# A change to a kernel

A Trainium2 kernel in raw Bass. Each change is traced through the code before it is run; then its result is given, and at the end why.

## The inputs

From the reference program:

~~~python
kernel_name = 'mk_gnn_resnorm_d4_gnn_r32_a03d55'
~~~

The reference program's inputs, by name, type and shape:

~~~text
x: float32 [3125, 64]
src: int32 [103125]
dst: int32 [103125]
edge_attr_64: float32 [103125, 64]
edge_weight: float32 [103125]
L0_gnn_W: float32 [64, 64]
L0_gnn_b: float32 [64]
L0_gnn_eps: float32 []
L1_gnn_qk_w: float32 [64, 64]
L1_gnn_qk_b: float32 [64]
L1_gnn_v_w: float32 [64, 64]
L1_gnn_v_b: float32 [64]
L1_gnn_o_w: float32 [64, 64]
L1_gnn_o_b: float32 [64]
L1_gnn_ln_g: float32 [64]
L1_gnn_ln_b: float32 [64]
L3_gnn_W_self: float32 [64, 64]
L3_gnn_b_self: float32 [64]
L3_gnn_W_self_high: float32 [64, 64]
L3_gnn_b_self_high: float32 [64]
L3_gnn_W_neigh: float32 [64, 64]
L3_gnn_b_neigh: float32 [64]
L3_gnn_W_neigh_high: float32 [64, 64]
L3_gnn_b_neigh_high: float32 [64]
L3_gnn_W_id: float32 [64, 64]
L3_gnn_b_id: float32 [64]
L3_gnn_w_att_low: float32 [1, 64]
L3_gnn_w_att_high: float32 [1, 64]
L3_gnn_w_att_mlp: float32 [1, 64]
L3_gnn_W_att: float32 [3, 3]
~~~

## The kernel

This version passes the check below. Parts that the changes do not touch are left out, as marked.

~~~python
from contextlib import ExitStack
import concourse.bass as bass
from concourse import mybir
P = 128
D = 64
NODES = 3125
EDGES = 103125
CHUNKS = -(-NODES // P)
NPAD = CHUNKS * P
LAST_NODES = NODES - (CHUNKS - 1) * P
FULL_TILES = EDGES // P
TILES = -(-EDGES // P)
TAIL_EDGES = EDGES - FULL_TILES * P
G = 8
GROUPS = -(-TILES // G)
LAST_TILES = TILES - (GROUPS - 1) * G
U = 4
ROUNDS = (GROUPS - 1) // U
# ... lines 19 to 24 left out
assert GROUPS == ROUNDS * U + 1 and TCOLS >= (GROUPS + 1) * G
GB = 9
WD = 42
# ... lines 28 to 43 left out
assert NG == BROUNDS * UB + 2 and NG % WB == 0 and NWB % WBUF == 0 and 3 * WD <= P
# ... lines 45 to 66 left out
def gnn_program(nc, ins, out):
    with ExitStack() as ctx:
        def sb(name, shape, dt=F32):
            return ctx.enter_context(nc.sbuf_tensor(name, shape, dt))
        def sem(name):
            return ctx.enter_context(nc.semaphore(name))
        qkv_table = nc.dram_tensor("qkv_table", [NPAD, 2 * D], F32, kind="Internal").ap()
        h0_table = nc.dram_tensor("h0_table", [NPAD, D], F32, kind="Internal").ap()
        h1_table = nc.dram_tensor("h1_table", [NPAD, D], F32, kind="Internal").ap()
        neigh_table = nc.dram_tensor("neigh_table", [NPAD, 2 * D], F32, kind="Internal").ap()
        weights_d = nc.dram_tensor("weight_matrix", [NG, P, CHUNKS * WD], F32, kind="Internal").ap()
# ... lines 78 to 114 left out
        idx = [sb(f"idx{k}", [P, max(G, GB)], I32) for k in range(U)]
        rows_g = ring(U, G, 2 * D + 1)
        attr = ring(U, G, D)
        msg = ring(U, G, D + 2)
        onehot = ring(U, G, P)
# ... lines 120 to 123 left out
        src_d, dst_d, w_d = ins["src"], ins["dst"], ins["edge_weight"]
# ... lines 125 to 136 left out
        def chained(dve, name):
            done, count = sem(f"{name}_chain"), [0]
            def link(instruction):
                count[0] += 1
                instruction.then_inc(done, 1)
                dve.wait_ge(done, count[0])
# ... lines 143 to 154 left out
        ld_edges, ld_w, ld_x, ld_base = sem("ld_edges"), sem("ld_w"), sem("ld_x"), sem("ld_base")
        cleared, consts, made = sem("cleared"), sem("consts"), sem("made")
        numbers_in, edges_t, edges_in, w_done, base0 = (sem("numbers_in"), sem("edges_t"), sem("edges_in"),
                                                        sem("w_done"), sem("base0"))
        counted = sem("counted")
        with ExitStack() as setup:
# ... lines 161 to 169 left out
            checks = setup_sb("checks", [1, 8])
# ... lines 171 to 175 left out
            with nc.Block() as block:
                @block.sync
                def _(sp):
# ... lines 179 to 185 left out
                    for n, (w, b) in enumerate(LINEAR):
                        sp.dma_start(w_stage[:, n, :], ins[w]).then_inc(ld_w, 16)
                        if b:
                            sp.dma_start(w_t[D:D + 1, n, :], ins[b].rearrange("(a d) -> a d", a=1)).then_inc(ld_w, 16)
                    full, last = node_rows(ins["x"])
# ... lines 191 to 195 left out
                def _(act):
# ... lines 197 to 208 left out
                    for n, name in enumerate(ROWS):
                        act.dma_start(rows[:, n, :], ins[name].partition_broadcast(P)).then_inc(ld_w, 16)
                    act.dma_start(w_att[:, :], ins["L3_gnn_W_att"].partition_broadcast(P)).then_inc(ld_w, 16)
                    act.dma_start(eps0[:, :], ins["L0_gnn_eps"].partition_broadcast(P)).then_inc(ld_w, 16)
# ... lines 213 to 232 left out
                def _(dve):
# ... lines 234 to 256 left out
                    dve.tensor_copy(src_idx[:, :], ps[:, PS_EDGE[0]:PS_EDGE[0] + TCOLS])
                    dve.tensor_scalar(src_c[:, :], ps[:, PS_EDGE[0]:PS_EDGE[0] + TCOLS], float(CENTRE), None,
                                      ALU.subtract).then_inc(edges_in, 1)
                    dve.wait_ge(edges_t, 2)
                    dve.tensor_copy(dst_g[:, :], ps[:, PS_EDGE[1]:PS_EDGE[1] + NG * GB]).then_inc(edges_in, 1)
                    dve.wait_ge(edges_t, 3)
                    link(dve.tensor_copy(weight[:, :], ps[:, PS_EDGE[2]:PS_EDGE[2] + TCOLS]))
                    link(dve.tensor_copy(w16[:, :], weight[:, :]))
                    link(dve.tensor_copy(w_hi[:, :], w16[:, :]))
                    link(dve.tensor_tensor(w_mid[:, :], weight[:, :], w_hi[:, :], ALU.subtract))
                    link(dve.tensor_scalar(w_mid[:, :], w_mid[:, :], MID, None, ALU.mult))
                    link(dve.tensor_reduce(wmax[:, 0:1], weight[:, :], AX_X, ALU.max))
                    link(dve.tensor_reduce(wmax[:, 1:2], weight[:, :], AX_X, ALU.min))
                    link(dve.tensor_scalar(wmax[:, 1:2], wmax[:, 1:2], -1.0, None, ALU.mult))
                    dve.tensor_tensor(wmax[:, 0:1], wmax[:, 0:1], wmax[:, 1:2], ALU.max).then_inc(edges_in, 1)
                    dve.wait_ge(ld_base, 5 * 16)
                    numbers, groups = firsts[0:1, 0:TILES], firsts[0:1, TILES:TILES + NG + 1]
                    link(dve.tensor_copy(numbers, first_dst[0:1, 0:TILES]))
                    dve.tensor_copy(groups, group_dst[0:1, 0:NG + 1]).then_inc(numbers_in, 1)
                    steps = stage_i[0:1, 0, :, :].rearrange("p b e -> p (b e)").bitcast(F32)
                    link(dve.tensor_tensor(steps[0:1, 0:TILES - 1], numbers[0:1, 1:TILES], numbers[0:1, 0:TILES - 1],
                                           ALU.subtract))
                    link(dve.tensor_reduce(checks[0:1, 0:1], steps[0:1, 0:TILES - 1], AX_X, ALU.min))
                    link(dve.tensor_scalar(checks[0:1, 4:5], checks[0:1, 0:1], 1.0, None, ALU.is_lt))
# ... lines 281 to 287 stand in the diff
                    link(dve.tensor_reduce(checks[0:1, 3:4], checks[0:1, 4:7], AX_X, ALU.max))
                    link(dve.tensor_copy(flag[:, :], checks[0:1, 3:4]))
                    group_cols = ps[:, PS_GROUP:PS_GROUP + NG].unsqueeze(2).broadcast_to([P, NG, GB])
                    by_group = dst_g[:, :].rearrange("p (g j) -> p g j", j=GB)
                    link(dve.tensor_tensor(by_group, by_group, group_cols, ALU.subtract))
                    link(dve.tensor_copy(dst_rel[:, :], ps[:, PS_EDGE[3]:PS_EDGE[3] + TCOLS]))
                    dve.wait_ge(w_done, 1)
                    dve.wait_ge(made, 3)
                    dve.tensor_copy(w_t[0:D, :, :], ps[0:D, PS_W:PS_W + 8 * D].rearrange("p (n d) -> p n d", d=D))
                    dve.tensor_copy(o_t[0:D, 0:D], ps[0:D, PS_W + BANK:PS_W + BANK + D])
                    link(dve.tensor_scalar(eps0_p1[:, :], eps0[:, :], 1.0, None, ALU.add))
                @block.tensor
                def _(pe):
                    def turn(n):
                        for b in range(TBLK):
                            t = pe.transpose(ps[:, PS_EDGE[n] + b * P:PS_EDGE[n] + (b + 1) * P],
                                             stage_f[:, n, b, :], ident[:, :])
                        t.then_inc(edges_t, 1)
                    pe.wait_ge(made, 1)
                    pe.wait_ge(numbers_in, 2)
                    turn(0)
                    turn(1)
                    turn(2)
                    pe.wait_ge(ld_w, LD_W)
# ... lines 312 to 325 left out
        def transpose_nodes(name):
            t_done, t_copied = sem(f"{name}_t_done"), sem(f"{name}_t_copied")
            banks = -(-CHUNKS // PER_BANK)
            with nc.Block() as block:
                @block.tensor
                def _(pe):
                    for c in range(CHUNKS):
                        t = pe.transpose(ps[0:D, c * P:(c + 1) * P], x[:, c, :], ident[:, :])
                        if c % PER_BANK == PER_BANK - 1 or c == CHUNKS - 1:
                            t.then_inc(t_done, 1)
                @block.scalar
                def _(act):
                    for b in range(banks):
                        end = min((b + 1) * BANK, NPAD)
                        act.wait_ge(t_done, b + 1)
                        nc.scalar.copy(x_t[0:D, b * BANK:end], ps[0:D, b * BANK:end]).then_inc(t_copied, 1)
                    act.wait_ge(t_copied, banks)
        pass_sems = {}
        def pass_sem(name):
            if name not in pass_sems:
                pass_sems[name] = sem(name)
            return pass_sems[name]
        def clear_pass_sems():
            with nc.Block() as block:
                @block.sync
                def _(sp):
# ... lines 352 to 359 stand in the diff
                pass_sem("general_staged"), pass_sem("general_mm_done"), pass_sem("general_onehot_in"), pass_sem("general_hot"),
                pass_sem("general_agg_free"), pass_sem("general_added"))
            summed, msg_in, relu_in = pass_sem("general_summed"), pass_sem("general_msg_in"), pass_sem("general_relu_in")
            out_rows = D + 2 if with_attr else width
            lhs = msg if with_attr else rows_g
            def window_sums(b):
                return ps[0:out_rows, (b % 2) * G * P:(b % 2 + 1) * G * P]
            with nc.Block() as block:
                @block.gpsimd
                def _(pool):
                    with when(pool, GENERAL):
                        def stage(g, k):
                            pool.tensor_copy(idx[k][:, 0:G], src_idx[:, bass.ds(g * G, G)]).then_inc(staged, 1)
                        def gather(g, k):
                            for j in range(G):
                                pool.indirect_dma_start(rows_g[:, k, j, 0:width], None, source,
                                                        bass.IndirectOffsetOnAxis(ap=idx[k][:, j:j + 1], axis=0)
                                                        ).then_inc(gathered[k], 16)
                        stage(0, 0)
                        with pool.Fori(0, ROUNDS) as r:
                            for k in range(U):
                                g = r * U + k
                                pool.wait_ge(mm_done, g + 1)
                                pool.wait_ge(staged, g + 1)
                                stage(g + 1, (k + 1) % U)
# ... lines 385 to 388 left out
                if with_attr:
                    @block.sync
                    def _(sp):
                        with when(sp, GENERAL):
                            by_tile = ins["edge_attr_64"][0:FULL_TILES * P, :].rearrange("(t p) d -> p t d", p=P)
                            with sp.Fori(0, ROUNDS) as r:
                                for k in range(U):
                                    g = r * U + k
# ... lines 397 to 400 left out
                            sp.dma_start(attr[0:TAIL_EDGES, 0, LAST_TILES - 1, :],
                                         ins["edge_attr_64"][FULL_TILES * P:EDGES, :]).then_inc(tail_in, 16)
                            sp.wait_ge(tail_in, 16)
                            sp.dma_start(attr[:, 0, 0:LAST_TILES - 1, :], by_tile[:, (GROUPS - 1) * G:FULL_TILES, :]
                                         ).then_inc(attr_in[0], 16)
                    @block.scalar
                    def _(act):
                        with when(act, GENERAL):
                            act.sem_inc(msg_in, U)
                            def relu_group(g, k):
                                act.wait_ge(summed, g + 1)
                                act.wait_ge(mm_done, g + 1)
                                nc.scalar.activation(msg[:, k, :, 0:D], attr[:, k, :, :], ACT.Relu).then_inc(relu_in, 1)
                                act.wait_ge(relu_in, g + 1)
                                nc.scalar.copy(msg[:, k, :, D + 1:D + 2],
                                               weight[:, bass.ds(g * G, G)].unsqueeze(2)).then_inc(msg_in, 1)
                            with act.Fori(0, ROUNDS) as r:
                                for k in range(U):
                                    relu_group(r * U + k, k)
                            relu_group(GROUPS - 1, 0)
                @block.tensor
                def _(pe):
                    with when(pe, GENERAL):
                        pe.sem_inc(mm_done, 3)
                        def products(g, k, r, tiles):
# ... lines 426 to 432 stand in the diff
                                mm = pe.matmul(window_sums(k)[:, j * P:(j + 1) * P], lhsT=lhs[:, k, j, 0:out_rows],
                                               rhs=onehot[:, k, j, :], start=True, stop=True)
                            mm.then_inc(mm_done, 1)
                        with pe.Fori(0, ROUNDS) as r:
                            for k in range(U):
                                products(r * U + k, k, r, G)
                        products(GROUPS - 1, 0, ROUNDS, LAST_TILES)
                @block.vector
                def _(dve):
                    with when(dve, GENERAL):
# ... lines 443 to 449 stand in the diff
                            dve.wait_ge(mm_done, g + 1)
                            hot_k = onehot[:, k, :, :]
                            eq = dve.tensor_tensor(hot_k, iota[:, :].unsqueeze(1).broadcast_to([P, G, P]),
                                                   dst_rel[:, bass.ds(g * G, G)].unsqueeze(2).broadcast_to([P, G, P]),
                                                   ALU.is_equal)
                            if weighted:
                                eq.then_inc(hot, 1)
                                dve.wait_ge(hot, g + 1)
                                dve.tensor_tensor(hot_k, hot_k,
                                                  weight[:, bass.ds(g * G, G)].unsqueeze(2).broadcast_to([P, G, P]),
                                                  ALU.mult).then_inc(onehot_in, 1)
                            else:
                                eq.then_inc(onehot_in, 1)
                        def accumulate(g, k, tiles):
                            _, bases = nc.values_load_multi_w_load_instructions(
                                first_dst[0:1, bass.ds(g * G, tiles)], engines=DVE_ONLY, min_val=0,
                                max_val=NODES - 1, skip_runtime_bounds_check_because=IN_RANGE)
                            dve.wait_ge(mm_done, g + 4)
                            for j in range(tiles):
                                window = agg[0:out_rows, bass.ds(bases[j], P)]
                                add = dve.tensor_tensor(window, window, window_sums(k)[:, j * P:(j + 1) * P], ALU.add)
                                if j < tiles - 1:
                                    add.then_inc(added, 1)
                                    dve.wait_ge(added, g * (G - 1) + (j + 1))
                            add.then_inc(agg_free, 1)
                            dve.wait_ge(agg_free, g + 3)
                        prepare(0, 0, 0)
                        with dve.Fori(0, ROUNDS) as r:
                            for k in range(U):
                                g = r * U + k
                                k1 = (k + 1) % U
# ... lines 481 to 488 stand in the diff
            t_done, src_t_in, s_done, clipped, exped, probs_in = (
                pass_sem("general_t_done"), pass_sem("general_src_t_in"), pass_sem("general_s_done"), pass_sem("general_clipped"),
                pass_sem("general_exped"), pass_sem("general_probs_in"))
            ps_t = ps[:, 0:G * P]
            ps_s = ps[:, G * P:2 * G * P]
            ps_o = ps[0:D + 1, 2 * G * P:3 * G * P]
            with nc.Block() as block:
                @block.gpsimd
                def _(pool):
                    with when(pool, GENERAL):
                        def stage(g, k):
                            pool.tensor_copy(idx[k][:, 0:G], src_idx[:, bass.ds(g * G, G)]).then_inc(staged, 1)
                        def gather(g, k):
                            for j in range(G):
                                pool.indirect_dma_start(rows_g[:, k, j, 0:2 * D], None, source,
                                                        bass.IndirectOffsetOnAxis(ap=idx[k][:, j:j + 1], axis=0)
                                                        ).then_inc(gathered[k], 16)
                        stage(0, 0)
                        with pool.Fori(0, ROUNDS) as r:
                            for k in range(U):
                                g = r * U + k
                                pool.wait_ge(mm_done, g + 1)
                                pool.wait_ge(staged, g + 1)
                                stage(g + 1, (k + 1) % U)
                                gather(g, k)
                        pool.wait_ge(mm_done, GROUPS)
                        pool.wait_ge(staged, GROUPS)
                        gather(GROUPS - 1, 0)
                @block.tensor
                def _(pe):
# ... lines 519 to 525 stand in the diff
                            t.then_inc(t_done, 1)
                        def score(g):
                            _, bases = nc.values_load_multi_w_load_instructions(
                                first_dst[0:1, bass.ds(g * G, G)], engines=PE_ONLY, min_val=0,
                                max_val=NODES - 1, skip_runtime_bounds_check_because=IN_RANGE)
                            pe.wait_ge(src_t_in, g + 2)
                            pe.wait_ge(clipped, g + 1)
                            for j in range(G):
                                mm = pe.matmul(ps_s[:, j * P:(j + 1) * P], lhsT=src_t[:, j, :],
                                               rhs=qk_t[0:D, bass.ds(bases[j], P)], start=True, stop=True)
                            mm.then_inc(s_done, 1)
                        def products(g, k, tiles):
                            pe.wait_ge(probs_in, g + 1)
                            pe.wait_ge(agg_free, g + 1)
                            for j in range(tiles):
                                mm = pe.matmul(ps_o[:, j * P:(j + 1) * P], lhsT=rows_g[:, k, j, D:2 * D + 1],
                                               rhs=probs[:, j, :], start=True, stop=True)
                            mm.then_inc(mm_done, 1)
                        turn(0, 0, 0)
                        score(0)
                        with pe.Fori(0, ROUNDS) as r:
                            for k in range(U):
                                g = r * U + k
                                turn(g + 1, (k + 1) % U, r + (k + 1) // U)
# ... lines 550 to 567 left out
                def _(dve):
                    with when(dve, GENERAL):
# ... lines 570 to 599 left out
                        with dve.Fori(0, ROUNDS) as r:
                            for k in range(U):
                                g = r * U + k
                                dve.wait_ge(probs_in, g + 1)
                                clip(g + 1, (k + 1) % U)
                                accumulate(g, G)
                                pick(g + 1, (k + 1) % U)
                        accumulate(GROUPS - 1, LAST_TILES)
        def ring_memsets():
            ones_in = sem("ones_in")
# ... lines 610 to 616 left out
        def build_pass():
            onehot_src = build_sb("onehot_src", [P, 2 * BT, NPAD], F16)
            hot_dst = build_sb("hot_dst", [P, 2, GB, WD])
            cols = build_sb("cols", [P, 2, GB, 3, WD], F16)
# ... lines 621 to 623 left out
            w_out = build_sb("w_out", [P, 2, CHUNKS, WD])
            gathered = [sem(f"b_gathered{k}") for k in range(2)]
            attr_in = [sem(f"b_attr_in{k}") for k in range(2)]
            stored = [sem(f"b_stored{k}") for k in range(2)]
            staged, summed, msg_in, tail_in, relu_in, ones_b = (
                sem("b_staged"), sem("b_summed"), sem("b_msg_in"), sem("b_tail_in"), sem("b_relu_in"), sem("b_ones"))
            hot_in, cols_in, source_in, block_done, half_done = (
                sem("b_hot_in"), sem("b_cols_in"), sem("b_source_in"), sem("b_block_done"), sem("b_half_done"))
            hi_in, moved, w_free, agg_mm, agg_in = (
                sem("b_hi_in"), sem("b_moved"), sem("b_w_free"), sem("b_agg_mm"), sem("b_agg_in"))
            HALVES = ((0, HALF), (HALF, CHUNKS))
            area = ps[:, 0:CHUNKS * P].rearrange("p (c n) -> p c n", n=P)
            ps_agg = ps[0:D + 2, 7 * BANK:7 * BANK + WD]
            def parity_count(r, k):
                return r * (UB // 2) + k // 2 + 1
            with nc.Block() as block:
                @block.gpsimd
                def _(pool):
                    with when(pool, USUAL):
# ... lines 643 to 645 left out
                        def gather(g, k, tiles=GB):
# ... lines 647 to 649 left out
                            for j in range(tiles):
                                pool.indirect_dma_start(rows_b[:, k % 2, j, :], None, ins["x"],
                                                        bass.IndirectOffsetOnAxis(ap=idx[k % UB][:, j:j + 1], axis=0)
                                                        ).then_inc(gathered[k % 2], 16)
                        def add(r, k, rows_now, tiles=GB):
                            pool.wait_ge(gathered[k % 2], rows_now)
# ... lines 656 to 668 left out
                def _(sp):
                    with when(sp, USUAL):
                        by_tile = ins["edge_attr_64"][0:FULL_TILES * P, :].rearrange("(t p) d -> p t d", p=P)
# ... lines 672 to 689 left out
                        sp.dma_start(attr_b[0:TAIL_EDGES, 1, LAST_GB - 1, :],
                                     ins["edge_attr_64"][FULL_TILES * P:EDGES, :]).then_inc(tail_in, 16)
# ... lines 692 to 697 left out
                def _(act):
                    with when(act, USUAL):
# ... lines 700 to 716 left out
                        def take_hi(g, k, half_at, blocks_at):
                            act.wait_ge(w_free, g + 1)
                            act.wait_ge(half_done, half_at)
                            for h, (c0, c1) in enumerate(HALVES):
                                if h:
                                    act.wait_ge(block_done, blocks_at)
                                nc.scalar.copy(w_out[:, k % 2, c0:c1, :], area[:, c0:c1, WD:2 * WD]).then_inc(hi_in, 1)
# ... lines 724 to 736 left out
                def _(pe):
                    with when(pe, USUAL):
                        pe.sem_inc(block_done, 6)
                        pe.sem_inc(agg_mm, 2)
                        def products(g, k, b, tiles, last):
# ... lines 742 to 744 left out
                            for h, (c0, c1) in enumerate(HALVES):
                                if b == 0:
                                    pe.wait_ge(moved, 2 * g + 1 + h)
                                for j in range(tiles):
                                    rhs = cols[:, k % 2, b * BT + j, :, :]
                                    for c in range(c0, c1):
                                        mm = pe.matmul(area[:, c, 0:3 * WD],
# ... lines 752 to 777 left out
                def _(dve):
                    with when(dve, USUAL):
# ... lines 780 to 783 left out
                        def destinations(g, k):
                            dve.tensor_tensor(hot_dst[:, k % 2, :, :], iota[:, 0:WD].unsqueeze(1).broadcast_to([P, GB, WD]),
                                              dst_g[:, bass.ds(g * GB, GB)].unsqueeze(2).broadcast_to([P, GB, WD]),
# ... lines 787 to 794 left out
                        def move(g, k, base):
                            for h, (c0, c1) in enumerate(HALVES):
                                dve.wait_ge(hi_in, 2 * g + 1 + h)
                                dve.wait_ge(moved, 2 * g + 2 + h)
                                window = adj[:, c0:c1, bass.ds(base, WD)]
                                dve.tensor_tensor(window, window, area[:, c0:c1, 0:WD], ALU.add)
                                dve.scalar_tensor_tensor(w_out[:, k % 2, c0:c1, :], area[:, c0:c1, 2 * WD:3 * WD],
                                                         1.0 / MID, w_out[:, k % 2, c0:c1, :], ALU.mult, ALU.add
                                                         ).then_inc(moved, 1)
                        def add_sums(g, base):
                            dve.wait_ge(agg_mm, g + 3)
                            window = agg[0:D + 2, bass.ds(base, WD)]
# ... lines 807 to 833 left out
        def dense_attention():
            SR = 5
            LAG = 3
            s_done, clipped, exped, probs_in, sum_mm, sum_in = (
                sem("d1_s_done"), sem("d1_clipped"), sem("d1_exped"), sem("d1_probs_in"), sem("d1_sum_mm"),
                sem("d1_sum_in"))
# ... lines 840 to 909 left out
        def dense_weighted(name, nodes):
            loaded = [sem(f"{name}_loaded{k}") for k in range(WBUF)]
            mm_done, added, free = sem(f"{name}_mm_done"), sem(f"{name}_added"), sem(f"{name}_free")
            with ExitStack() as scope:
                wm = scope.enter_context(nc.sbuf_tensor(f"{name}_wm", [P, WBUF, WB, CHUNKS, WD], F32))
                ps_w = [ps[0:D, n * BANK:n * BANK + WB * WD] for n in range(WBUF)]
                with nc.Block() as block:
# ... lines 917 to 927 left out
                    def _(pe):
                        with when(pe, USUAL):
                            pe.sem_inc(mm_done, WBUF)
                            with pe.Fori(0, NWB // WBUF) as r:
                                for k in range(WBUF):
# ... lines 933 to 935 left out
                                    for c in range(CHUNKS):
                                        mm = pe.matmul(ps_w[k].rearrange("p (g n) -> p g n", n=WD),
# ... lines 938 to 941 left out
                    def _(dve):
                        with when(dve, USUAL):
                            dve.sem_inc(free, WBUF)
                            dve.sem_inc(added, 1)
                            with dve.Fori(0, NWB // WBUF) as r:
                                for k in range(WBUF):
# ... lines 948 to 952 left out
                                    for j in range(WB):
                                        dve.wait_ge(added, n * WB + j + 1)
                                        window = agg[0:D, bass.ds(bases[j], WD)]
                                        dve.tensor_tensor(window, window, ps_w[k][:, j * WD:(j + 1) * WD], ALU.add
# ... lines 957 to 959 left out
        def dense_neighbours():
            CR = 5
            EVEN, ODD = (CHUNKS + 1) // 2, CHUNKS // 2
            counts_a, counts_v, mm_done, out_in = sem("d4_counts_a"), sem("d4_counts_v"), sem("d4_mm"), sem("d4_out")
# ... lines 964 to 998 left out
                                for c in range(CHUNKS):
                                    if c % 2 == 0:
                                        pe.wait_ge(counts_a, b * EVEN + c // 2 + 1)
                                    else:
                                        pe.wait_ge(counts_v, b * ODD + c // 2 + 1)
                                    pe.matmul(ps[:, 0:w], lhsT=table[:, c, :], rhs=cf[:, c % CR, 0:w],
                                              start=(c == 0), stop=(c == CHUNKS - 1)).then_inc(mm_done, 1)
                            with pe.Fori(0, NDB) as b:
                                dests(b, DB)
                            dests(NDB, NPAD - NDB * DB)
        def layer_norm(dve, link, into, of, sqrt_in, sqrt_out, n, eps=LN_EPS):
            mean, var, rstd = stat[:, 1, :], stat[:, 2, :], stat[:, 3, :]
            link(dve.tensor_reduce(mean, of[:, :, :], AX_X, ALU.add))
            link(dve.tensor_scalar(mean, mean, 1.0 / D, None, ALU.mult))
            link(dve.tensor_tensor(of[:, :, :], of[:, :, :], over_features(mean), ALU.subtract))
            link(dve.tensor_tensor(y3[:, :, :], of[:, :, :], of[:, :, :], ALU.mult))
            link(dve.tensor_reduce(var, y3[:, :, :], AX_X, ALU.add))
            dve.tensor_scalar(var, var, 1.0 / D, eps, ALU.mult, ALU.add).then_inc(sqrt_in, 1)
            dve.wait_ge(sqrt_out, n + 1)
            link(dve.reciprocal(rstd, stat[:, 4, :]))
            link(dve.tensor_tensor(into[:, :, :], of[:, :, :], over_features(rstd), ALU.mult))
        def take_roots(act, sqrt_in, sqrt_out, count):
            for n in range(count):
# ... lines 1022 to 1028 stand in the diff
        x_t = sb("x_t", [D + 1, NPAD])
        table = sb("table", [P, CHUNKS, 2 * D])
        h01 = sb("h01", [P, CHUNKS, D])
        y = sb("y", [P, CHUNKS, D])
        y2 = sb("y2", [P, CHUNKS, D])
        y3 = sb("y3", [P, CHUNKS, D])
        layer0 = ExitStack()
        h_t = layer0.enter_context(nc.sbuf_tensor("h_t", [D + 1, NPAD], F32))
        bias_ones = sem("bias_ones")
        with nc.Block() as block:
            @block.vector
            def _(dve):
                dve.memset(x_t[D:D + 1, :], 1.0).then_inc(bias_ones, 1)
                dve.memset(h_t[D:D + 1, :], 1.0).then_inc(bias_ones, 1)
                dve.wait_ge(bias_ones, 2)
        transpose_nodes("x0")
        h_in, mm0, sq_in, sq_out, deg_in, deg_out = (sem("h_in"), sem("mm0"), sem("n0_sq_in"), sem("n0_sq_out"),
                                                     sem("deg_in"), sem("deg_out"))
        PS_DEG = 4 * BANK
        with nc.Block() as block:
            @block.vector
            def _(dve):
                link = chained(dve, "n0")
                dve.scalar_tensor_tensor(h_t[0:D, :], x_t[0:D, :], eps0_p1[0:D, 0:1], agg[0:D, 0:NPAD],
# ... lines 1053 to 1086 left out
        def to_table(name, slot, relu_norm, dram):
            lin, lin_in, written = sem(f"{name}_lin"), sem(f"{name}_lin_in"), sem(f"{name}_written")
# ... lines 1089 to 1120 left out
        transpose_nodes("x1")
        to_table("qkv", W_QK, False, qkv_table)
        qt_done, qt_in = sem("qt_done"), sem("qt_in")
        with nc.Block() as block:
            @block.tensor
            def _(pe):
                for b in range(-(-NPAD // BANK)):
                    end = min((b + 1) * BANK, NPAD)
                    pe.matmul(ps[0:D, b * BANK:end], lhsT=w_t[:, W_QK, :], rhs=x_t[:, b * BANK:end],
                              start=True, stop=True).then_inc(qt_done, 1)
            @block.scalar
            def _(act):
                for b in range(-(-NPAD // BANK)):
                    end = min((b + 1) * BANK, NPAD)
                    act.wait_ge(qt_done, b + 1)
                    nc.scalar.copy(qk_t[0:D, b * BANK:end], ps[0:D, b * BANK:end]).then_inc(qt_in, 1)
                act.wait_ge(qt_in, -(-NPAD // BANK))
        v_in = sem("v_in")
        with nc.Block() as block:
            @block.vector
            def _(dve):
                dve.memset(qk_t[0:D, NPAD:AGG], 0.0).then_inc(v_in, 1)
                dve.memset(qk_t[D:P, :], 0.0).then_inc(v_in, 1)
# ... lines 1144 to 1150 stand in the diff
        mm1, sq1_in, sq1_out, num_in, h0_in, h0_written = (sem("mm1"), sem("n1_sq_in"), sem("n1_sq_out"),
                                                           sem("num_in"), sem("h0_in"), sem("h0_written"))
        with nc.Block() as block:
            @block.tensor
            def _(pe):
                for c in range(CHUNKS):
                    t = pe.matmul(ps[:, c * P:c * P + D + 1], lhsT=agg[0:D + 1, c * P:(c + 1) * P], rhs=o_t[:, :],
                                  start=True, stop=True)
                t.then_inc(mm1, 1)
            @block.vector
            def _(dve):
                link = chained(dve, "n1")
                view = ps[:, 0:NPAD].rearrange("p (c d) -> p c d", d=P)
                den = stat[:, 5, :]
                dve.wait_ge(mm1, 1)
                link(dve.tensor_scalar(den, view[:, :, D], 1e-3, None, ALU.max))
                link(dve.reciprocal(den, den))
                link(dve.tensor_tensor(y[:, :, :], view[:, :, 0:D], over_features(den), ALU.mult))
                link(dve.tensor_tensor(y[:, :, :], y[:, :, :], over_chunks(rows[:, R_OB, :]), ALU.add))
                link(dve.tensor_tensor(y[:, :, :], y[:, :, :], x[:, :, :], ALU.add))
                layer_norm(dve, link, y, y, sq1_in, sq1_out, 0)
                link(dve.tensor_tensor(y[:, :, :], y[:, :, :], over_chunks(rows[:, R_LNG, :]), ALU.mult))
                link(dve.tensor_tensor(y[:, :, :], y[:, :, :], over_chunks(rows[:, R_LNB, :]), ALU.add))
                link(dve.tensor_tensor(y[:, :, :], y[:, :, :], x[:, :, :], ALU.add))
                layer_norm(dve, link, x, y, sq1_in, sq1_out, 1)
                dve.tensor_tensor(y2[:, :, :], x[:, :, :], over_features(norm2[:, :]), ALU.mult).then_inc(h0_in, 1)
                link(dve.memset(agg[:, :], 0.0))
            @block.scalar
            def _(act):
                take_roots(act, sq1_in, sq1_out, 2)
            @block.sync
            def _(sp):
                sp.wait_ge(h0_in, 1)
                sp.dma_start(h0_table.rearrange("(c p) d -> p c d", p=P), y2[:, :, :]).then_inc(h0_written, 16)
                sp.wait_ge(h0_written, 16)
        def agg_by_node(pe, done, features):
            for c in range(CHUNKS):
# ... lines 1188 to 1194 stand in the diff
        with nc.Block() as block:
            @block.tensor
            def _(pe):
                agg_by_node(pe, turned2, D)
            @block.vector
            def _(dve):
                link = chained(dve, "n2")
                dve.wait_ge(turned2, 1)
                view = ps[:, 0:NPAD].rearrange("p (c d) -> p c d", d=P)[:, :, 0:D]
                link(dve.tensor_tensor(y[:, :, :], view, over_features(norm2[:, :]), ALU.mult))
                dve.tensor_tensor(y2[:, :, :], y[:, :, :], over_features(norm2[:, :]), ALU.mult).then_inc(h1_in, 1)
                link(dve.tensor_tensor(h01[:, :, :], x[:, :, :], y[:, :, :], ALU.add))
                link(dve.memset(agg[:, :], 0.0))
            @block.sync
            def _(sp):
# ... lines 1210 to 1216 stand in the diff
        with nc.Block() as block:
            @block.tensor
            def _(pe):
                agg_by_node(pe, turned3, D)
            @block.vector
            def _(dve):
                link = chained(dve, "n3")
                dve.wait_ge(turned3, 1)
                view = ps[:, 0:NPAD].rearrange("p (c d) -> p c d", d=P)[:, :, 0:D]
                link(dve.tensor_tensor(y[:, :, :], view, over_features(norm2[:, :]), ALU.mult))
                link(dve.tensor_tensor(y[:, :, :], y[:, :, :], h01[:, :, :], ALU.add))
                link(dve.scalar_tensor_tensor(y[:, :, :], y[:, :, :], 1.0 / 3.0, x[:, :, :], ALU.mult, ALU.add))
                layer_norm(dve, link, x, y, sq3_in, sq3_out, 0)
                link(dve.memset(agg[:, :], 0.0))
            @block.scalar
            def _(act):
# ... lines 1233 to 1239 stand in the diff
        own, own_in = sem("own"), sem("own_in")
        with nc.Block() as block:
            @block.tensor
            def _(pe):
                for n in range(3):
                    if n:
                        pe.wait_ge(own_in, n)
                    for c in range(CHUNKS):
                        t = pe.matmul(ps[:, c * D:(c + 1) * D], lhsT=x_t[:, c * P:(c + 1) * P],
                                      rhs=w_t[:, W_SELF + n, :], start=True, stop=True)
                    t.then_inc(own, 1)
            @block.scalar
            def _(act):
                for n in range(3):
                    act.wait_ge(own, n + 1)
                    nc.scalar.activation(low[:, n, :, :], ps[:, 0:CHUNKS * D].rearrange("p (c d) -> p c d", d=D),
                                         ACT.Relu).then_inc(own_in, 1)
                act.wait_ge(own_in, 3)
        turned4, sq4_in, sq4_out, logits_in, sig_in, shifted, expd, out_in, written = (
            sem("turned4"), sem("n4_sq_in"), sem("n4_sq_out"), sem("logits_in"), sem("sig_in"), sem("shifted"),
            sem("expd"), sem("out_in"), sem("out_written"))
        with nc.Block() as block:
            @block.tensor
# ... lines 1263 to 1337 left out
~~~

## The check

Each version is built for the chip and then run in the instruction-level simulator with its race detector on. The run must end, and the outputs must be finite and agree with the reference within bounds. A version can fail by a data race, a semaphore race, a deadlock, NaN or inf, wrong values, a read of memory that it has not written, or a refusal by the build. The simulator fills memory that was never written with NaN and refuses most reads of bytes that still belong to an earlier tile.

## Change 1, to the kernel above

~~~diff
--- before.py
+++ after.py
@@ -281,7 +281,7 @@
                     dve.wait_ge(numbers_in, 4)
                     link(dve.tensor_tensor(steps[0:1, 0:NG], groups[0:1, 1:NG + 1], groups[0:1, 0:NG], ALU.subtract))
                     link(dve.tensor_reduce(checks[0:1, 1:2], steps[0:1, 0:NG], AX_X, ALU.max))
-                    link(dve.tensor_scalar(checks[0:1, 5:6], checks[0:1, 1:2], float(WD - 1), None, ALU.is_gt))
+                    link(dve.tensor_scalar(checks[0:1, 5:6], checks[0:1, 1:2], 1.0, None, ALU.is_gt))
                     dve.wait_ge(edges_t, 6)
                     link(dve.tensor_reduce(checks[0:1, 2:3], ps[0:1, PS_WMAX:PS_WMAX + P], AX_X, ALU.max))
                     link(dve.tensor_scalar(checks[0:1, 6:7], checks[0:1, 2:3], W_MAX, None, ALU.is_gt))
@@ -352,8 +352,11 @@
                     with when(sp, GENERAL):
                         for s in pass_sems.values():
                             sp.sem_clear(s)
-        def edge_pass(name, source, width, with_attr=False, weighted=False):
-            gathered = [pass_sem(f"general_gathered{k}") for k in range(U)]
+        gathered_rows = [sem(f"general_gathered{k}") for k in range(U)]
+        def before(k, passes):
+            return passes * (ROUNDS + (1 if k == 0 else 0)) * 16 * G
+        def edge_pass(passes, source, width, with_attr=False, weighted=False):
+            gathered = gathered_rows
             attr_in = [pass_sem(f"general_attr_in{k}") for k in range(U)]
             tail_in = pass_sem("general_tail_in")
             staged, mm_done, onehot_in, hot, agg_free, added = (
@@ -426,7 +429,7 @@
                             if with_attr:
                                 pe.wait_ge(msg_in, g + 1 + U)
                             else:
-                                pe.wait_ge(gathered[k], (r + 1) * 16 * G)
+                                pe.wait_ge(gathered[k], before(k, passes) + (r + 1) * 16 * G)
                             pe.wait_ge(onehot_in, g + 1)
                             pe.wait_ge(agg_free, g + 1)
                             for j in range(tiles):
@@ -443,7 +446,7 @@
                         dve.sem_inc(agg_free, 2)
                         def prepare(g, k, r):
                             if with_attr:
-                                dve.wait_ge(gathered[k], (r + 1) * 16 * G)
+                                dve.wait_ge(gathered[k], before(k, passes) + (r + 1) * 16 * G)
                                 dve.wait_ge(attr_in[k], (r + 1) * 16)
                                 dve.tensor_tensor(attr[:, k, :, :], attr[:, k, :, :], rows_g[:, k, :, 0:D],
                                                   ALU.add).then_inc(summed, 1)
@@ -481,8 +484,8 @@
                                 prepare(g + 1, k1, r + (k + 1) // U)
                                 accumulate(g, k, G)
                         accumulate(GROUPS - 1, 0, LAST_TILES)
-        def attention_pass(name, source):
-            gathered = [pass_sem(f"general_gathered{k}") for k in range(U)]
+        def attention_pass(passes, source):
+            gathered = gathered_rows
             staged, mm_done, hot, agg_free, added = (
                 pass_sem("general_staged"), pass_sem("general_mm_done"), pass_sem("general_hot"),
                 pass_sem("general_agg_free"), pass_sem("general_added"))
@@ -519,7 +522,7 @@
                     with when(pe, GENERAL):
                         pe.sem_inc(mm_done, 3)
                         def turn(g, k, r):
-                            pe.wait_ge(gathered[k], (r + 1) * 16 * G)
+                            pe.wait_ge(gathered[k], before(k, passes) + (r + 1) * 16 * G)
                             pe.wait_ge(src_t_in, g + 1)
                             for j in range(G):
                                 t = pe.transpose(ps_t[:, j * P:(j + 1) * P], rows_g[:, k, j, 0:P], ident[:, :])
@@ -1022,7 +1025,7 @@
                 act.wait_ge(sqrt_in, n + 1)
                 nc.scalar.activation(stat[:, 4, :], stat[:, 2, :], ACT.Sqrt).then_inc(sqrt_out, 1)
         ring_memsets()
-        edge_pass("p0", ins["x"], D, with_attr=True)
+        edge_pass(0, ins["x"], D, with_attr=True)
         clear_pass_sems()
         build_pass()
         build.close()
@@ -1144,7 +1147,7 @@
                 dve.memset(v_one[:, :, D:D + 1], 1.0).then_inc(v_in, 1)
                 dve.tensor_copy(v_one[:, :, 0:D], table[:, :, D:2 * D]).then_inc(v_in, 1)
                 dve.wait_ge(v_in, 4)
-        attention_pass("p1", qkv_table)
+        attention_pass(1, qkv_table)
         clear_pass_sems()
         dense_attention()
         layer1.close()
@@ -1188,7 +1191,7 @@
                 t = pe.transpose(ps[:, c * P:c * P + features], agg[0:features, c * P:(c + 1) * P],
                                  ident[0:features, 0:features])
             t.then_inc(done, 1)
-        edge_pass("p2", h0_table, D, weighted=True)
+        edge_pass(2, h0_table, D, weighted=True)
         clear_pass_sems()
         dense_weighted("d2", y2)
         turned2, h1_in, h1_written = sem("turned2"), sem("h1_in"), sem("h1_written")
@@ -1210,7 +1213,7 @@
                 sp.wait_ge(h1_in, 1)
                 sp.dma_start(h1_table.rearrange("(c p) d -> p c d", p=P), y2[:, :, :]).then_inc(h1_written, 16)
                 sp.wait_ge(h1_written, 16)
-        edge_pass("p3", h1_table, D, weighted=True)
+        edge_pass(3, h1_table, D, weighted=True)
         clear_pass_sems()
         dense_weighted("d3", y2)
         turned3, sq3_in, sq3_out = sem("turned3"), sem("n3_sq_in"), sem("n3_sq_out")
@@ -1233,7 +1236,7 @@
                 take_roots(act, sq3_in, sq3_out, 1)
         transpose_nodes("x3")
         to_table("neigh", W_NEIGH, True, neigh_table)
-        edge_pass("p4", neigh_table, 2 * D)
+        edge_pass(4, neigh_table, 2 * D)
         clear_pass_sems()
         dense_neighbours()
         low = sb("low", [P, 3, CHUNKS, D])
~~~

### Trace

1. The diff, in order.
 - `checks[0:1, 5:6]`: the threshold `float(WD - 1)` = 41.0 becomes 1.0, before `flag` is formed.
 - `gathered_rows` is made once by `sem(...)` with U = 4 semaphores, outside `pass_sems`; `before(k, passes)` is new. `edge_pass` takes `passes` instead of `name`.
 - `products` and `prepare` in `edge_pass`: the waits on `gathered[k]` gain `before(k, passes)`.
 - `attention_pass` has the same signature change; `turn` gains the offset.
 - The five calls pass 0, 1 (attention), 2, 3 and 4.

2. Constants. 103125 / 128 gives FULL_TILES = 805, TAIL_EDGES = 85 and TILES = 806. GROUPS = 101, LAST_TILES = 6, ROUNDS = 25, and 25·4 + 1 = 101 satisfies the assertion.

3. Threshold. `steps` holds the differences of group first destinations, and their maximum goes to `checks[0:1, 1:2]`. NG groups of 9 tiles hold 1152 edges each, and 103125 edges over 3125 nodes is 33 per node on average, so some group must advance by about 35 nodes or more. That exceeds 1.0, so the compare gives 1.0 and the maximum over columns 4:7 is at least 1. `flag` now selects GENERAL if, as the names suggest, it feeds `when`; its reading is not printed. The immediate is a legal fp32 scalar on VectorE, and the `link` waits remain. The general passes therefore run, and the USUAL bodies are skipped.

4. How many increments does one pass put on each `gathered[k]`? `gather` issues G = 8 indirect DMAs of 16 each, so 128 per group. Slot 0 takes groups 0, 4, ..., 96 and then 100: 26 groups, 3328. Slots 1 to 3 take 25 groups: 3200. In `attention_pass` this is printed in full, with `gather(GROUPS - 1, 0)` after the loop. In `edge_pass` the last four lines of the pool body are left out; `products(GROUPS - 1, 0, ROUNDS, LAST_TILES)` needs the same last gather. `gather` loops over G, not over the 6 tiles, so the last group also adds 128. `before(0, 1)` = 26·128 = 3328 and `before(1, 1)` = 3200. Both agree.

5. Pass 0, an edge pass with attributes. `prepare(0, 0, 0)` waits for 0 + 128. At r = 0, k = 3, `prepare(g + 1, 0, 1)` waits for 256 on slot 0 for group 4. A middle trip, r = 12, k = 1, prepares group 50 in slot 2 with 13·128 = 1664: slot 2 has groups 2, 6, ..., 50, thirteen of them. The last, r = 24, k = 3, prepares group 100 with r argument 25: 3328. All three are exact.

6. Pass 1, attention. `turn(0, 0, 0)` waits for 3328 + 128 = 3456, which needs the first new gather. `turn(1, 1, 0)` waits for 3200 + 128 = 3328 on slot 1. `turn(100, 0, 25)` waits for 6656, the exact end of two passes.

7. Passes 2 to 4. Pass 2 slot 0 starts from 6656 and pass 3 from 9984. Pass 4 ends slot 0 at 4·3328 + 3328 = 16640 and slot 3 at 16000. `products` with r = 24, k = 3 waits for 4·3200 + 3200 = 16000. Could 16640 overflow a semaphore? The Trainium skill does not give a maximum, and this value also fits in 16 signed bits. No printed line suggests a refusal.

8. Do two gathers on one slot share a semaphore while both are in flight? The page "DMA: Bandwidth & Descriptors" warns that an intermediate value does not identify which DMA landed and that overlapping users of one semaphore can satisfy a wait wrongly. The eight DMAs of one group share it, but the wait is for all 128. The group g gather needs `pool.wait_ge(mm_done, g + 1)`; `mm_done` starts at 3, so g − 2 completed products are required. That covers group g − 3, hence also g − 4, the prior user of the slot. Products of g − 4 follow its full gathered wait directly, or through `summed`, `relu_in` and `msg_in` in pass 0. No second batch overlaps the first.

9. Across passes, is anything in flight when the next gather begins? Groups 97 to 100 are each waited for by `prepare`, `products` or `turn`, and every body ends inside an `nc.Block()`. The final `agg_free` wait, g + 3 = 103, follows the last add of an edge pass. No gather increment is left over, so the larger base is exact.

10. Does clearing still fit? `clear_pass_sems` walks `pass_sems.values()`, and the four gather semaphores are no longer in it. The others, such as `mm_done` (which returns to 0 and gets 3 again), are still cleared between blocks. No clear touches `gathered_rows`, so counts persist as `before` assumes. `b_gathered{k}` are different names, and pool adds to those only under USUAL. The semaphore total is unchanged: four left the dictionary and four were made directly.

11. Is data valid on the general path now that it runs? `edge_pass(4, neigh_table, 2 * D)` has `out_rows` = 128 and gathers 0:128 into `rows_g`. Attention reads `rows_g[:, k, j, D:2 * D + 1]`, whose last column no gather writes; `ring_memsets` with `ones_in` is the likely writer, but its body is left out. In pass 0, attribute tiles 6 and 7 of group 100 hold finite values from group 96, and the tail tile's upper partitions hold older ring data. Products use only 6 tiles. Padding destinations in `dst_rel` are built in left-out lines.

12. Do the PSUM windows hold? `window_sums(b)` is 1024 fp32 columns, banks 0-1 or 2-3. `products(g)` waits `agg_free` ≥ g + 1; with 2 preset, that requires the add of group g − 2, the same half. `accumulate` waits `mm_done` ≥ g + 4, which is products of g complete. Attention uses banks 0-1, 2-3 and 4-5, and each matmul output is 512 bytes inside one bank. The increments ride on matmuls, which complete in program order.

13. Names and operands. `name` no longer exists in either pass; printed bodies use only literal `general_...` strings. Some attention lines for PE, scalar and vector are left out, and their use of `name` or `gathered` cannot be checked. The integer plus loop expression in the wait is of the same affine kind as `2 * g + 1 + h`.

14. Weighing. The riskiest new access is the first read of `rows_g` in pass 1 against counts carried from pass 0. It is closed by `pe.wait_ge(gathered[k], before(k, passes) + (r + 1) * 16 * G)` at 3456, one full group above the 3328 left by pass 0. Remaining risk lies in the newly selected general path's left-out lines. The forecast is that the version passes.

Verdict before the run: it passes the check (chance of passing: 82 in 100).

### Result

The version passed the check.

## Why change 1 passed

A near version deadlocked:

~~~text
DeadlockException: Deadlock detected!
simulate(): machine quiescent with 6 timeline(s) still parked — deadlock:
  The program has branches, so an instruction said to be still to come may never run.
  Core 0: PL is stuck at I-4690 (DMACopy, kernel.py:503): it waits for descriptor-ring space: Sem118 is 384 and must be >= 3584.
  Core 0: SP is stuck at I-5777 (EventSemaphore, just before kernel.py:146): barrier_Pool_Activation_PE_DVE_SP_release (Sem97) is 0 and must be >= 1. PL I-5780 (EventSemaphore) would add 4, but comes 55 instructions after I-4690, where PL is stuck; 18 more instructions would add to it.
[cut]
~~~

From that version to this one (the hunks that bear on the fault; 5 others are left out):

~~~diff
--- before.py
+++ after.py
@@ -353,6 +353,9 @@
                         for s in pass_sems.values():
                             sp.sem_clear(s)
-        def edge_pass(name, source, width, with_attr=False, weighted=False):
-            gathered = [pass_sem(f"general_gathered{k}") for k in range(U)]
+        gathered_rows = [sem(f"general_gathered{k}") for k in range(U)]
+        def before(k, passes):
+            return passes * (ROUNDS + (1 if k == 0 else 0)) * 16 * G
+        def edge_pass(passes, source, width, with_attr=False, weighted=False):
+            gathered = gathered_rows
             attr_in = [pass_sem(f"general_attr_in{k}") for k in range(U)]
             tail_in = pass_sem("general_tail_in")
@@ -427,5 +430,5 @@
                                 pe.wait_ge(msg_in, g + 1 + U)
                             else:
-                                pe.wait_ge(gathered[k], (r + 1) * 16 * G)
+                                pe.wait_ge(gathered[k], before(k, passes) + (r + 1) * 16 * G)
                             pe.wait_ge(onehot_in, g + 1)
                             pe.wait_ge(agg_free, g + 1)
@@ -444,5 +447,5 @@
                         def prepare(g, k, r):
                             if with_attr:
-                                dve.wait_ge(gathered[k], (r + 1) * 16 * G)
+                                dve.wait_ge(gathered[k], before(k, passes) + (r + 1) * 16 * G)
                                 dve.wait_ge(attr_in[k], (r + 1) * 16)
                                 dve.tensor_tensor(attr[:, k, :, :], attr[:, k, :, :], rows_g[:, k, :, 0:D],
@@ -482,6 +485,6 @@
                                 accumulate(g, k, G)
                         accumulate(GROUPS - 1, 0, LAST_TILES)
-        def attention_pass(name, source):
-            gathered = [pass_sem(f"general_gathered{k}") for k in range(U)]
+        def attention_pass(passes, source):
+            gathered = gathered_rows
             staged, mm_done, hot, agg_free, added = (
                 pass_sem("general_staged"), pass_sem("general_mm_done"), pass_sem("general_hot"),
@@ -520,5 +523,5 @@
                         pe.sem_inc(mm_done, 3)
                         def turn(g, k, r):
-                            pe.wait_ge(gathered[k], (r + 1) * 16 * G)
+                            pe.wait_ge(gathered[k], before(k, passes) + (r + 1) * 16 * G)
                             pe.wait_ge(src_t_in, g + 1)
                             for j in range(G):
~~~

The riskiest place is the Pool queue's own bookkeeping in pass 1, the first gathers after a `clear_pass_sems()`. The near version's message says Pool was stuck at a `DMACopy` waiting "for descriptor-ring space: Sem118 is 384 and must be >= 3584". No `wait_ge` in the source asks for this. It is a wait tied to the cumulative count of the DMA's semaphore.

The numbers fit a cleared semaphore. A slot other than 0 gets 25·128 = 3200 in pass 0, and 3200 + 384 = 3584. Slot 0 fits too: 3328 + 256 = 3584. So Sem118 is likely one of the four `general_gathered` semaphores, though the message does not say which, with 384 = 3·128, three attention groups, landed since the clear. The near version made these with `pass_sem(...)`, so `sp.sem_clear(s)` zeroed them while the ring's target kept counting.

Here `gathered_rows = [sem(f"general_gathered{k}") for k in range(U)]` stays outside `pass_sems`, so no clear reaches it. The kernel's waits then need `before(k, passes)`: 3328 per pass for slot 0 and 3200 for the others, exactly what `gather` adds.

The message gives only the ring wait and its target; that the target keeps counting over a clear is read from the two numbers and from the repair that passed. The Trainium skill says that software-generated descriptors live in rings in SBUF of limited size. The original kernel clears too, but under `when(sp, GENERAL)`; its threshold `float(WD - 1)` likely left GENERAL untaken. Both versions compared here presumably share the 1.0 threshold, as their diff does not touch it.

On a chip. No chip run of this version is shown, and a pass in the simulator leaves that open.

The trace in hindsight. The forecast was right. Steps 4 to 7 and 10 decided it: 26·128 = 3328, 25·128 = 3200, slot 0's end 5·3328 = 16640, and "No clear touches `gathered_rows`". The trace treated persistence only as an accounting matter for the kernel's own waits. It never asked whether Pool's descriptor ring also waits on these counts, so the reason for the change was missed. Steps 3, 4, 11 and 13 rested partly on left-out lines: the use of `flag`, the final gather of `edge_pass`, the ones column and the attention bodies. The pass settles these for this input, as well as the doubt over the size 16640 in the build and simulator; the near deadlock in the attention gather shows that the general path is taken.

To carry over. When a semaphore incremented by Pool-issued DMAs is cleared between passes, check whether descriptor-ring space is also counted on it. If it is left uncleared instead, recount every wait's base per slot, including the slot that takes the extra group.
